# A change to a kernel

A Trainium2 kernel in raw Bass. Each change is traced through the code before it is run; then its result is given, and at the end why.

## The kernel

This version passes the check below. Parts that the changes do not touch are left out, as marked.

~~~python
def build_decoder(nc, t):
    from contextlib import ExitStack
    import concourse.bass as bass
    from concourse import mybir
    fp32, fp32r, i32 = mybir.dt.float32, mybir.dt.float32r, mybir.dt.int32
    ALU, ACT, AX = mybir.AluOpType, mybir.ActivationFunctionType, mybir.AxisListType.X
    NB, L, D = t["x"].shape
    P = 128
    H = L // 2
    DC = D // P
    DI = t["w_out"].shape[0]
    KB = DI // P
# ... lines 13 to 17 left out
    E, _, F = t["w1"].shape
# ... lines 19 to 24 left out
    QN = 4
    Q = NS // QN
    SLOTS = KB * Q
    SUB = QN * L
# ... lines 29 to 35 left out
    LAST = NB - 1
    EXP_SET, LN_SET, SILU_SET = "natural_log_exp_and_others", "natural_log", "silu_and_others"
    ctx = ExitStack()
    with ctx:
# ... lines 40 to 49 left out
        for name, n in (
            ("bc", 2 * NS * L), ("u", UB * SUB), ("delta", KB * L), ("dx", KB * L), ("xc", 2 * KB * L),
# ... lines 52 to 58 left out
        at = [0]
        def const(n):
            at[0] += n
            return cst[:, at[0] - n:at[0]]
        ident, ones = const(P), const(P)
        before = const(H)
# ... lines 65 to 67 left out
        iota16 = cst[:, at[0] - 3 * E:at[0] - E]
# ... lines 69 to 73 left out
        at[0] = 0
        def part(n):
            at[0] += n
            return small[:, at[0] - n:at[0]]
        a_neg = part(KB * NS)
        conv_w = part(KB * 4).rearrange("p (k w) -> p k w", k=KB)
        conv_b, _, d_skip, _ = part(KB), part(KB), part(KB), part(KB)
        norm_w, g_res = part(DC), part(DC)
# ... lines 82 to 86 left out
        x2e_last = sb("x2e_last", [H, 2, ROW])
        decay = sb("decay", [H + 1, 2, L])
        mask = sb("mask", [H, 2, NB])
        st = sb("st", [H, 6])
        routed = lambda e2: x2e_last if e2 == LAST else x2e
        ln = sb("ln", [H, 4, 9])
        cs = sb("cs", [H, 2, 5])
        onehot = sb("onehot", [H, 2, E])
        lg = sb("lg", [H, 2, 2, E])
        rt = sb("rt", [H, 4, 2])
        slot_i = sb("slot_i", [H, 2], i32)
        before_n = sb("before_n", [H, E])
        mst = sb("mst", [H, 6])
        mln = sb("mln", [H, 4])
        with nc.sbuf_tensor("arena", [P, size[0]], fp32) as arena:
            pass
        DIGITS = -(-PL // H) * NB * (L // 16 + 16)
        with nc.sbuf_tensor("up_to_rows", [P, plan["x_res"][0]], fp32), nc.sbuf_tensor("digits", [P, DIGITS], fp32) as digits:
            pass
        def flat(name):
            o, n = plan[name]
            return arena[:, o:o + n]
        bc = flat("bc").rearrange("p (w n l) -> p w n l", w=2, n=NS)
        u = flat("u").rearrange("p (k n l) -> p k n l", k=UB, n=QN)
        u_flat = flat("u").rearrange("p (k m) -> p k m", k=UB)
        delta = flat("delta").rearrange("p (k l) -> p k l", k=KB)
        dx = flat("dx").rearrange("p (k l) -> p k l", k=KB)
        xc = flat("xc").rearrange("p (w k l) -> p w k l", w=2, k=KB)
        gate = flat("gate").rearrange("p (w k l) -> p w k l", w=2, k=KB)
        xT = flat("xT").rearrange("p (c l) -> p c l", c=DC)
        xn = flat("xn").rearrange("p (c l) -> p c l", c=DC)
        w1p = flat("w1p").rearrange("p (k l) -> p k l", k=KB)
        sp3 = flat("sp3").rearrange("p (i k l) -> p i k l", i=2, k=2)
        w_in = flat("w_in").rearrange("p (c e) -> p c e", c=DC)
        w_out = flat("w_out").rearrange("p (k d) -> p k d", k=KB)
        w_x = flat("w_x").rearrange("p (k r) -> p k r", k=KB)
        w_xa = flat("w_xa").rearrange("p (c d) -> p c d", c=DC)
        x_res = flat("x_res").rearrange("p (h d) -> p h d", h=2)
        r = flat("r").rearrange("p (h d) -> p h d", h=2)
        hx = flat("hx").rearrange("p (h d) -> p h d", h=2)
        hT = flat("hT").rearrange("p (h c l) -> p h c l", h=2, c=DC)
        ctxt = flat("ctx").rearrange("p (c d) -> p c d", c=2)
        pl_i = arena[0:NB, plan["u"][0]:plan["u"][0] + PL].bitcast(i32)
        CH, HI, LO = -(-PL // H), L // 16, 16
        CB = CH * NB
        moe_at = [0]
        def moe(name, n):
            moe_at[0] += n
            return sb(name, [P, n])
        w1, w1_hi, w1_lo, w2, w2_hi, w2_lo = [[] for _ in range(6)]
        EARLY = 0
        NW = DC * GF * P
        for g in range(NG):
            with nc.sbuf_tensor(f"weights{g}", [P, 2 * NW], fp32) as as_loaded:
                pass
            for buf, (u1, u2) in ((as_loaded, (w1, w2)), (moe(f"weights_lo{g}", 2 * NW), (w1_lo, w2_lo)),
                                  (moe(f"weights_hi{g}", 2 * NW), (w1_hi, w2_hi))):
                u1.append(buf[:, 0:NW].rearrange("p (c f) -> p c f", c=DC))
                u2.append(buf[:, NW:2 * NW].rearrange("p (f d) -> p f d", f=GF))
            EARLY += moe_at[0] <= plan["gate"][0]
        xe_hi, xe_lo = [moe(f"xe_{part}", DC * CAP).rearrange("p (c n) -> p c n", c=DC) for part in ("hi", "lo")]
        HR = 4
        h_hi, h_lo = [moe(f"hidden_{part}", HR * CAP).rearrange("p (f n) -> p f n", f=HR) for part in ("hi", "lo")]
        xrow = [moe(f"xrow{k}", CM * ROW).rearrange("p (m d) -> p m d", m=CM) for k in range(2)]
        res = [moe(f"res{m}", D)[0:H] for m in range(CM)]
        oT = moe("results_T", DC * CAP).rearrange("p (c n) -> p c n", c=DC)
        assert moe_at[0] <= size[0] and EARLY and HR == GF and NW == GF * D
        r32 = lambda ap: ap.bitcast(fp32r)
        ids = sb("ids", [H, 2, CM], i32)
        pl_f = arena[0:NB, plan["u"][0] + SUB:plan["u"][0] + SUB + CH * H]
        pl_z = arena[0:NB, plan["delta"][0]:plan["delta"][0] + PL]
        o = plan["u"][0] + 2 * SUB
        above = arena[0:H, o:o + CB * (HI + 1)].rearrange("p (m n) -> p m n", m=CB)
        o += CB * (HI + 1)
        sixteenth, high, low = [arena[0:H, o + i * CB:o + (i + 1) * CB] for i in range(3)]
        counted = arena[0:HI, o + 3 * CB:o + 3 * CB + LO * NB]
        assert CH * H <= SUB and o + 3 * CB + LO * NB <= plan["u"][0] + plan["u"][1]
        is_high = digits[0:H, 0:CB * HI].rearrange("p (m n) -> p m n", m=CB)
        is_low = digits[0:H, CB * HI:CB * (HI + LO)].rearrange("p (m n) -> p m n", m=CB)
        pl_w = arena[0:NB, plan["u"][0]:plan["u"][0] + PL]
# ... lines 167 to 172 stand in the diff
        bc_dram = dram("bc_rows", (2, 2 * NS, L))
        mask_dram = dram("mask_rows", (L, NB))
        xe_dram = dram("expert_rows", (E * CAP, ROW))
        out_rows = t["out"].rearrange("b l d -> (b l) d")
        s_cst, s_small, s_win, s_winz, s_wx, s_wrest, s_pl, s_bidx, s_digit, s_rows, s_prefill = map(sem, (
            "cst_loaded", "small_loaded", "w_in_loaded", "w_in_z_loaded", "w_x_loaded", "rest_loaded", "patch_lens_loaded", "numbers_ready",
            "digit_step", "masks_stored", "slots_prefilled"))
        s_pat, s_plstep, s_mask, s_wxi, s_wz, s_wxa, s_a0, s_aneg = map(sem, (
            "prefill_pattern", "patch_step", "masks_loaded", "w_xi_scaled", "w_z_scaled", "w_xa_scaled", "a_exp", "a_ready"))
        xT_loaded, sq_ready, lnv_ready, rinv_ready, xn_ready = map(sem, (
            "xT_loaded", "sq_ready", "lnv_ready", "rinv_ready", "xn_ready"))
        w_full = [sem(f"work_full{k}") for k in range(4)]
        w_free = [sem(f"work_free{k}") for k in range(4)]
        tap_ready, cv_step, conv_done, xc_ready, gate_ready = map(sem, ("tap_ready", "conv_step", "conv_done", "xc_ready", "gate_ready"))
        bc_stored = sem("bc_stored")
        bc_loaded = [sem(f"bc_loaded{q}") for q in range(Q)]
        sp_step, sp_ready, dl_step, delta_done = map(sem, (
            "softplus_step", "softplus_ready", "delta_step", "delta_done"))
        decay_ready, u_ready, scan_done, p_ready, pooled_ready, sum_done, y_done, skip_ready, multiplied, y_plain = map(sem, (
            "decay_ready", "u_ready", "scan_done", "p_ready", "pooled_ready", "sum_done", "y_done", "skip_ready", "pooled_multiplied",
            "y_written_whole"))
        x_res_loaded, ctx_loaded, ctx_step, ctx_ready = map(sem, ("x_res_loaded", "ctx_loaded", "ctx_step", "ctx_ready"))
        g_exp = sem("depool_exp")
        mv_step, n1_step, n2_step, normed, token_set, hx_ready, out0_ready, out0_stored = map(sem, (
            "moments_step", "norm1_step", "norm2_step", "rows_normalised", "token_set", "hx_ready", "out0_ready", "out0_stored"))
        rt_step, ex_ready, scattered = map(sem, ("router_step", "router_exp_ready", "rows_scattered"))
        row_loaded = [sem("row_loaded0"), sem("row_loaded1")]
        w_loaded = [sem(f"weights_loaded{g}") for g in range(NG)]
        w_hi, w1_split, w2_split = map(sem, ("weights_hi", "w1_split", "w2_split"))
        t_full, t_hi, t_split, h_full, hid_hi, hid_split, h_used, o_full, o_copied, b_full, o_free = map(sem, (
            "xeT_full", "xeT_hi", "xeT_split", "hidden_full", "hidden_hi", "hidden_split", "hidden_used", "o_full", "o_copied", "rows_back", "o_free"))
        mm_step, me_step, ids_ready = map(sem, ("moe_moments_step", "moe_rstd_step", "ids_ready"))
        out_scattered = [sem("out_scattered0"), sem("out_scattered1")]
        last_clear = sem("last_rows_cleared")
        first_rows = [sem(f"first_rows{m}") for m in range(CM)]
        wait_kept = sem("wait_kept")
        def need(eng, s, value):
            if not isinstance(value, int) or value > 0:
                eng.wait_ge(s, value)
        def apart(eng):
            eng.sem_inc(wait_kept, 1)
        JOB_BANK = {"xi0": 0, "xi1": 1, "xi2": 0, "xi3": 1, "tx0": 1, "tx1": 0, "rt": 0, "rank": 1, "xp": 0, "out0": 0,
# ... lines 215 to 222 stand in the diff
        ACT_AT = {"norm2.0": 1, "tap0": 3, "drop0": 3.01, "norm2.1": 4, "tap1": 4.01, "tap2": 4.02, "tx0": 5, "tx1": 5.01,
                  "drop1": 6, "sq0": 7, "tap3": 8, "sq1": 9, "skip1": 9.01, "exp": 11, "silu": 11.01, "hx0": 12, "xp": 14,
                  "skip2": 15, "sp0": 16, "t0": 17, "sp1": 18, "z0": 19, "depool": 21, "z1": 23, "hx1": 23.01, "z2": 24,
                  "t1": 24.01, "sp2": 25, "skip3": 26, "z3": 27, "square": 27.01, "sp3": 28, "logs": 30, "skip0": 31}
        DVE_AT = {"norm21.0": 1, "norm21.1": 1.01, "norm21.2": 2, "conv0.1": 3, "conv0.2": 3.01, "conv0.3": 3.02,
                  "conv1.1": 4, "conv1.2": 4.01, "conv1.3": 4.02, "conv2.1": 4.03, "conv2.2": 4.04, "conv2.3": 4.05,
                  "gate3": 5, "best.0": 6, "best.1": 6.01, "best.2": 7, "best.3": 7.01, "best.4": 7.02, "conv3.1": 9,
                  "conv3.2": 9.01, "conv3.3": 9.02, "res0.0": 11, "res0.1": 11.01, "res0.2": 11.02, "gate0": 13,
                  "res1.0": 14, "chance.0": 14.01, "chance.1": 15, "res1.1": 15.01, "corr0": 16, "slots.0": 17,
                  "slots.1": 17.01, "slots.2": 17.02, "slots.3": 17.03, "corr1": 18, "res1.2": 20, "patches": 21,
                  "gate1": 24, "corr2": 25, "corr3": 28, "w_xa": 29, "gate2": 29.01, "norm20.0": 30, "norm20.1": 30.01,
                  "norm20.2": 30.02}
        POOL_AT = {"delta1": 4, "delta2": 4.01, "delta3": 12, "scatter": 24, "ctx": 30, "delta0": 32, "xn": 32.01}
        in_order = lambda names: {name: k for k, name in enumerate(names.split())}
        PE_FIRST = in_order("""xi0.0 xi0.1 xi1.0 xi1.1 xi2.0 xi2.1 xi3.0 xi3.1 counts z0.0 z0.1 xp dt0 dt1 dt2 dt3 ssq z1.0 z1.1 z2.0
                               z2.1 z3.0 z3.1 plain""")
        ACT_FIRST = in_order("""w_z tap0 tap1 tap2 tap3 silu z0 square xp sp0 sp1 sp2 sp3 z1 logs skip0 z2 z3""")
        DVE_FIRST = in_order("""conv0.1 conv0.2 conv0.3 conv1.1 conv1.2 conv1.3 conv2.1 conv2.2 conv2.3 conv3.1
                                conv3.2 conv3.3 counted corr0 corr1 corr2 corr3""")
        PE_LAST = {"tx0": 4, "tx1": 4.01, "rt": 4.02, "out0.0": 6, "out0.1": 7, "out0.2": 7.01, "out0.3": 7.02, "out1.0": 7.03,
                   "out1.1": 7.04, "out1.2": 9, "out1.3": 9.01, "t0": 12, "rank": 14, "t1": 16, "plug": 18, "xatt0.0": 18.01,
                   "xatt0.1": 19, "xatt0.2": 20.02, "xatt1.0": 20.03, "xatt1.1": 21, "xatt1.2": 22, "last0.0": 23, "last0.1": 24,
                   "last1.0": 25, "last1.1": 26, "last0.2": 28, "last1.2": 29, "next0": 30}
        ACT_LAST = {"norm2.0": 1, "drop0": 3.01, "norm2.1": 4, "tx0": 5, "tx1": 5.01, "drop1": 6, "sq0": 7, "sq1": 9, "skip1": 9.01,
                    "exp": 11, "silu": 11.01, "hx0": 13, "skip2": 15, "t0": 17, "hx1": 18, "t1": 19, "depool": 22,
                    "skip3": 26, "next2.0": 27, "next2.1": 29, "drop_next0": 29.5, "drop_next1": 30, "sq_next0": 31, "sq_next1": 31.01}
        DVE_LAST = {"norm21.0": 1, "norm21.1": 1.01, "norm21.2": 2, "gate3": 5, "best.0": 6, "best.1": 6.01, "best.2": 7, "best.3": 7.01,
                    "best.4": 7.02, "res0.0": 11, "res0.1": 11.01, "res0.2": 11.02, "gate0": 13, "res1.0": 14, "chance.0": 14.01,
                    "chance.1": 15, "res1.1": 15.01, "res1.2": 16, "slots.0": 17, "slots.1": 17.01, "slots.2": 17.02,
                    "slots.3": 17.03, "patches": 21, "gate1": 22, "norm20.0": 23, "norm20.1": 23.01,
                    "norm20.2": 23.02, "last1.0": 25, "last1.1": 25.01, "last1.2": 25.02, "gate2": 28}
        POOL_LAST = {"delta1": 4, "delta2": 4.01, "delta3": 12, "ctx": 16, "scatter": 22}
        PE_DRAIN = in_order("""plug out0.3 tx0 tx1 out1.3 rt.0 t0 rt xatt0.0 rank t1 xatt0.1 xatt0.2 xatt1.0 xatt1.1 xatt1.2""")
        ACT_DRAIN = in_order("""tx0 depool tx1 hx0 t0 hx1 exp t1 w1_hi""")
        ACT_END = in_order("""norm2.0 drop0 w2_hi tx0 norm2.1 tx1 exp drop1""")
        DVE_DRAIN = in_order("""gate3 patches res0.0 res0.1 res0.2 res1.0 res1.1 res1.2 best.0 best.1 best.2 best.3 best.4
                                chance.0 chance.1 slots.0 slots.1 slots.2 slots.3 norm20.0 norm20.1 norm20.2 w1_lo""")
# ... lines 260 to 266 stand in the diff
                 "plug": -1, "out0": -1, "out1": -1, "t0": -1, "t1": -1, "xatt0": -1, "xatt1": -1,
                 "tx0": -2, "tx1": -2, "rt": -2, "rank": -2}
        FULL0, FIRST = 2, -2
        bank_of = {n: k for k, names in enumerate(BANKS) for n in names}
        jobs_of = {s: [[n for n in names if 0 <= s + AHEAD[n] < NB] for names in BANKS] for s in range(FIRST, NB + 2)}
        first_jobs = sorted(sum(jobs_of[-1], []), key=lambda j: FIRST_PART(PE_FIRST, j))
        jobs_of[-1] = [first_jobs[k::4] for k in range(4)]
        jobs_of[LAST] = [sorted(names, key=lambda j: FIRST_PART(PE_LAST, j)) for names in jobs_of[LAST]]
        jobs_of[NB] = [["out0", "t0", "xatt0"], ["out1", "t1", "xatt1"], ["tx0", "plug", "rt"], ["tx1", "rank"]]
        jobs_of[NB + 1] = [["rt"], ["rank"], ["tx1"], ["tx0"]]
        base_of = {FIRST: [0] * len(BANKS)}
        for s in range(FIRST, NB + 2):
            base_of[s + 1] = [n + len(names) for n, names in zip(base_of[s], jobs_of[s])]
        def job(step, name):
            k = bank_of[name]
            if isinstance(step, int):
                k = next(k for k in range(4) if name in jobs_of[step][k])
                return k, base_of[step][k] + jobs_of[step][k].index(name)
            m = len(BANKS[k])
            return k, step * m + (base_of[FULL0][k] + BANKS[k].index(name) - FULL0 * m)
        def job_full(eng, step, name):
            k, before_it = job(step, name)
            eng.wait_ge(w_full[k], before_it + 1)
            return job_bank[k], w_free[k]
        def job_copied(eng, step, name):
            k, before_it = job(step, name)
            eng.wait_ge(w_free[k], before_it + 1)
        def jobs_copied(eng, step, names):
            for k in range(4):
                order = jobs_of[step][k] if isinstance(step, int) else BANKS[k]
                mine = [n for n in order if n in names]
                if mine:
                    job_copied(eng, step, mine[-1])
        def squared(step):
            return gate[:, 1, 0:DC, :] if isinstance(step, int) and step == -1 else xn
        def stages(step):
            if isinstance(step, int):
                return 0 <= step + 2 < NB, 0 <= step + 1 < NB, 0 <= step < NB, 0 <= step - 1 < NB, 0 <= step - 2 < NB
            return True, True, True, True, True
        POOLED = tuple(range(1, SLOTS - Q, 4))
        MADE = SLOTS - len(POOLED)
        ADDED = (5, 9, 13, 17)
        made = lambda s: s + 1 - sum(p <= s for p in POOLED)
        pooled = lambda s: sum(p <= s for p in POOLED)
        def product_made(eng, b, s):
            if s in POOLED:
                eng.wait_ge(pooled_ready, b * len(POOLED) + pooled(s))
            else:
                need(eng, p_ready, b * MADE + made(s))
        NEVER = 10 ** 6
        def run_steps(eng, body):
            for s in range(FIRST, FULL0):
                body(s, s % 2)
            for s in range(FULL0, LAST - 3):
                body(s, s % 2)
            for s in range(LAST - 3, NB + 2):
                body(s, s % 2)
        assert (LAST - 3 - FULL0) % 2 == 0
        def woven(side, main, scan, after=None):
            due = next(side, NEVER)
            for s in range(SLOTS):
                if scan:
                    main(s)
                while due < s + 1:
                    due = next(side, NEVER)
                if scan and after:
                    after(s)
            while due < NEVER:
                due = next(side, NEVER)
        def together(at, *parts):
            due = [next(part, None) for part in parts]
            while any(due):
                first = min((i for i, name in enumerate(due) if name), key=lambda i: at[due[i]])
                yield at[due[first]]
                due[first] = next(parts[first], None)
        decays = [ring[:, 0, 0:SUB], ring[:, 1, 0:SUB]]
        block = ctx.enter_context(nc.Block())
        @block.sync
        def _(sp):
            sp.dma_start(cst[:], t["cst"]).then_inc(s_cst, 16)
# ... lines 347 to 362 left out
            def body(b, par):
                pre, pro, scan, epi, tail = stages(b)
# ... lines 365 to 370 left out
                if pro:
                    job_copied(sp, b, "xp")
# ... lines 373 to 376 left out
                if scan:
                    if epi:
                        job_copied(sp, b, "out1")
                        apart(sp)
                    sp.dma_start(x_res[0:H], t["x"].rearrange("b (h p) d -> b p h d", p=H)[b]).then_inc(x_res_loaded, 16)
                if pro:
                    sp.wait_ge(bc_stored, nxt * 16 + 16)
                    apart(sp)
                    for q in range(Q):
                        if scan:
# ... lines 387 to 393 left out
                if scan:
                    if epi:
                        k, n = job(b, "xatt1")
# ... lines 397 to 450 left out
        def _(act):
# ... lines 452 to 474 left out
            def routed_rows(e, h):
# ... lines 476 to 486 left out
                if h == 0:
                    if e == LAST:
# ... lines 489 to 510 left out
            def logs(b):
                pre, pro = stages(b)[0:2]
                nc.scalar.preload_act_table_set(LN_SET)
                if pro:
# ... lines 515 to 569 left out
            def gates(b, par):
                pre, pro, scan = stages(b)[0:3]
                nc.scalar.preload_act_table_set(SILU_SET)
                if scan:
                    job_copied(act, b - 1, "z3")
                    nc.scalar.activation(gate[:, par], gate[:, par], ACT.Silu).then_inc(gate_ready, 1)
                if pro:
                    jobs_copied(act, b, ("xi0", "xi1", "xi2", "xi3"))
# ... lines 578 to 582 left out
            def z_copied(b, par, j):
                if j == 0 and stages(b)[3]:
                    k, n = job(b, "out1")
# ... lines 586 to 592 left out
            def side(b, par):
                pre, pro, scan, epi, tail = stages(b)
# ... lines 595 to 607 left out
                def routing():
# ... lines 609 to 612 left out
                    job_copied(act, b, "rt")
# ... lines 614 to 626 left out
                def channels():
                    yield "xp"
                    need(act, bc_stored, nxt * 16)
                    bank, free = job_full(act, b, "xp")
                    nc.scalar.activation(dbl[:], bank[0:3 * R, 0:L], ACT.Identity, bias=one_row[0:3 * R]).then_inc(free, 1)
                def steps():
# ... lines 633 to 635 left out
                def gate_inputs():
# ... lines 637 to 657 left out
                def next_rows():
                    yield "square"
                    act.wait_ge(xT_loaded, (b + 2) * 16 + 16)
                    if scan and pro:
                        k, n = job(b, "z3")
# ... lines 663 to 674 left out
                return together(ACT_FIRST if first else ACT_LAST if b == LAST else ACT_DRAIN if b == NB else ACT_END if b == NB + 1 else ACT_AT, *(part() for part, there in (
                    (lambda: rows("norm2.", e2), tail and b != NB), (lambda: rows("next2.", e), b == LAST), (routing, tail),
                    (lambda: dropped("drop", e2), tail and b != NB), (lambda: dropped("drop_next", e), b == LAST),
                    (taps, pro), (silus, pro or scan), (channels, pro), (steps, pro), (gate_inputs, pro), (residuals, epi),
                    (context, epi), (lambda: context_rows("sq", e), epi and b != NB), (lambda: context_rows("sq_next", b), b == LAST),
                    (depool, epi), (next_rows, pre), (logarithms, pre or pro), (weights, first), (skips, scan), (first_skip, pro),
# ... lines 681 to 748 left out
        def _(pool):
# ... lines 750 to 762 left out
            def side(b, par):
                pre, pro, scan, epi, tail = stages(b)
# ... lines 765 to 791 left out
                def next_rows():
                    yield "xn"
                    pool.wait_ge(rinv_ready, b + 3)
                    if pro:
                        k, n = job(b, "z3")
# ... lines 797 to 799 left out
                return together(POOL_LAST if b == LAST else POOL_DRAIN if not scan and not pre else POOL_AT, *(part() for part, there in (
                    (late_steps, scan), (first_steps, pro), (scatter, tail), (context, epi), (next_rows, pre)) if there))
# ... lines 802 to 840 left out
        def _(dve):
# ... lines 842 to 859 left out
            numbers = ring[0:H, 0, 0:CB]
# ... lines 861 to 875 left out
            def tokens_counted():
                dve.wait_ge(s_bidx, 2)
                nc.vector.tensor_scalar(counted.rearrange("p (l b) -> p b l", b=NB), ring[0:HI, 1, 0:NB * LO].rearrange("p (b l) -> p b l", b=NB),
# ... lines 879 to 934 left out
            def best_expert(b, e2, n):
                yield "best.0"
                bank, free = job_full(dve, b, "rt")
                both = lambda i: bank[0:H, i * 2 * E:(i + 1) * 2 * E].rearrange("p (h e) -> p h e", h=2)
                logits, at_best, place, first = both(0), both(1), both(2), bank[0:H, 6 * E:6 * E + 2]
                nc.vector.tensor_reduce(rt[:, 0, :], logits, AX, ALU.max).then_inc(rt_step, 1)
                yield "best.1"
                dve.wait_ge(rt_step, n + 1)
                best = rt[:, 0, :].unsqueeze(2).to_broadcast([H, 2, E])
                nc.vector.tensor_tensor(at_best, logits, best, ALU.is_ge).then_inc(rt_step, 1)
# ... lines 945 to 953 left out
                nc.vector.tensor_scalar(rt[:, 1, :], first, float(CAP), None, ALU.mult).then_inc(rt_step, 1)
                nc.vector.tensor_tensor(lg[:, 0], logits, best, ALU.subtract).then_inc(free, 1)
            def chance(e2, n):
                yield "chance.0"
                dve.wait_ge(ex_ready, e2 + 1)
                nc.vector.tensor_reduce(rt[:, 2, :], lg[:, 1], AX, ALU.add).then_inc(rt_step, 1)
                yield "chance.1"
                dve.wait_ge(rt_step, n + 7)
                if e2 < LAST:
                    need(dve, scattered, e2 * 32)
                nc.vector.reciprocal(routed(e2)[:, :, D], rt[:, 2, :]).then_inc(rt_step, 1)
            def slots_of(b, n):
# ... lines 966 to 977 left out
                nc.vector.tensor_tensor(rt[:, 3, :], place[:, 0], rt[:, 1, :], ALU.add).then_inc(rt_step, 1)
                yield "slots.3"
                if b - 2 == LAST:
                    dve.wait_ge(scattered, LAST * 32)
                dve.wait_ge(rt_step, n + 13)
                nc.vector.tensor_tensor(slot_i[:], place[:, 1], rt[:, 3, :], ALU.add).then_inc(free, 1)
# ... lines 984 to 994 left out
            def side(b, par):
                pre, pro, scan, epi, tail = stages(b)
# ... lines 997 to 1016 left out
                def routing():
# ... lines 1018 to 1039 left out
                return together(DVE_FIRST if first else DVE_LAST if b == LAST else DVE_DRAIN if b == NB else DVE_END if b == NB + 1 else DVE_AT, *(part() for part, there in (
                    (last_gate, epi), (gates, scan), (rows, tail and b != NB), (last_rows, b == LAST), (expert_weights, b >= NB), (convolutions, pro), (routing, tail), (residuals, epi),
                    (corrections, pro), (patched, epi), (all_masks, first), (context_weights, isinstance(b, int) and b == 0)) if there))
# ... lines 1043 to 1139 left out
        def _(pe):
            def start_job(step, name):
                k, n = job(step, name)
# ... lines 1143 to 1146 left out
            def transposes(step, name, src):
                bank, full = start_job(step, name)
                for c in range(DC):
                    last = nc.tensor.transpose(bank[:, c * H:(c + 1) * H], src[:, c * P:(c + 1) * P], ident[0:H, 0:H])
# ... lines 1151 to 1168 left out
            def dt_project(step, j):
                bank, full = start_job(step, f"dt{j}")
                job_copied(pe, step, "xp")
# ... lines 1172 to 1175 left out
            def out_project(step, par, h, pairs, name="out"):
                for j in pairs:
# ... lines 1178 to 1182 left out
                    k, n = job(step, f"out{h}")
# ... lines 1184 to 1211 left out
                last.then_inc(full, 1)
            def patches_to_here(b, e):
                bank, full = start_job(b, "plug")
                if e == 0:
                    pe.wait_ge(s_mask, 16)
                for c in range(2):
                    last = nc.tensor.matmul(bank[0:H, 0:L], mask[:, c, e:e + 1].to_broadcast([H, H]), upto[0:H, c, :],
                                            start=(c == 0), stop=(c == 1))
                last.then_inc(full, 1)
            def logits(b, halves):
                if 0 in halves:
                    start_job(b, "rt")
                k, n = job(b, "rt")
                for h in halves:
                    job_copied(pe, b, f"tx{h}")
                    for c in range(DC):
                        last = nc.tensor.matmul(job_bank[k][0:H, h * E:(h + 1) * E], hT[:, h, c, :], wr[:, c, :],
                                                start=(c == 0), stop=(c == DC - 1))
                if 1 in halves:
                    last.then_inc(w_full[k], 1)
            def ranks(b, e2):
                bank, full = start_job(b, "rank")
                pe.wait_ge(rt_step, e2 * 13 + 5)
                cols = bank[0:H, 0:3 * E].rearrange("p (i e) -> p i e", i=3)
                nc.tensor.matmul(cols, ident[0:H, 0:H], before_n[:].unsqueeze(1).to_broadcast([H, 3, E]), start=True, stop=False)
                nc.tensor.matmul(cols[:, 0:2], before[0:H, :], onehot[:], start=False, stop=False)
                nc.tensor.matmul(cols[:, 1:3], ones[0:H, 0:H], onehot[:, 0:1, :].to_broadcast([H, 2, E]), start=False, stop=False)
                nc.tensor.matmul(cols[:, 2], ones[0:H, 0:H], onehot[:, 1], start=False, stop=True).then_inc(full, 1)
            def channels(b, nxt, par):
                bank, full = start_job(b, "xp")
                if isinstance(b, int) and b == -1:
                    pe.wait_ge(s_wx, 16 * 2)
                pe.wait_ge(xc_ready, nxt + 1)
                for k in range(KB):
                    last = nc.tensor.matmul(bank[0:3 * R, 0:L], w_x[:, k, :], xc[:, 1 - par, k, :],
                                            start=(k == 0), stop=(k == KB - 1))
                last.then_inc(full, 1)
            def squares(b):
                bank, full = start_job(b, "ssq")
                pe.wait_ge(sq_ready, b + 3)
                for c in range(DC):
                    last = nc.tensor.matmul(bank[:, 0:L], ones, squared(b)[:, c, :], start=(c == 0), stop=(c == DC - 1))
                last.then_inc(full, 1)
            def rows_turned(step, e2, h):
                pe.wait_ge(normed, e2 * 2 + (h + 1))
                transposes(step, f"tx{h}", routed(e2)[:, h])
            def side(b, par):
                pre, pro, scan, epi, tail = stages(b)
                nxt, e, e2 = b + 1, b - 1, b - 2
                def inputs():
                    for j in range(PAIRS):
                        yield from in_project(b, f"xi{j}", j, 0)
                def gate_inputs():
                    for j in range(PAIRS):
                        yield from in_project(b, f"z{j}", j, 1)
                def tokens():
                    yield "counts"
                    pe.wait_ge(s_digit, 6)
                    for row in range(NB):
                        for c in range(CH):
                            n = c * NB + row
                            last = nc.tensor.matmul(ring[0:HI, 1, row * LO:(row + 1) * LO], r32(is_high[:, n, :]), r32(is_low[:, n, :]),
                                                    start=(c == 0), stop=(c == CH - 1))
                    last.then_inc(s_bidx, 1)
                def plain():
                    yield "plain"
                    for j in range(2):
                        pe.wait_ge(w_free[2 + j], len(jobs_of[-1][2 + j]))
                        apart(pe)
                        nc.tensor.matmul(yb[j][:, 0:2 * L], ident, w_in[:, 0, 0:2 * L], start=True, stop=True).then_inc(y_plain, 1)
                def steps():
                    yield "xp"
                    channels(b, nxt, par)
                    for j in range(PAIRS):
                        yield f"dt{j}"
                        dt_project(b, j)
                def routing():
                    for h in range(b == NB, 2):
                        yield f"tx{h}"
                        rows_turned(b, e2, h)
# ... lines 1292 to 1302 stand in the diff
                    yield "next0"
                    rows_turned(NB, e, 0)
# ... lines 1305 to 1310 stand in the diff
                def patches():
                    yield "plug"
                    patches_to_here(b, e)
                def context():
                    for h in range(2):
                        yield f"t{h}"
                        pe.wait_ge(hx_ready, e * 2 + (h + 1))
                        transposes(b, f"t{h}", hx[0:H, h])
                    for h in range(2):
                        yield from cross(b, h)
                def next_rows():
# ... lines 1322 to 1328 stand in the diff
            def body(b, par):
                def main(s):
                    k, q = s // Q, s % Q
                    o = yb[(k // 2) % 2][:, (k % 2) * L:(k % 2 + 1) * L]
                    if q == 0:
                        if k % 2 == 0:
                            pe.wait_ge(skip_ready, b * PAIRS + (k // 2 + 1))
                            apart(pe)
                    if s + 1 in ADDED:
                        return
                    product_made(pe, b, s)
                    for i in range(QN):
                        last = nc.tensor.matmul(o, ident, u[:, u_of(b, s), i, :], start=False, stop=(q == Q - 1 and i == QN - 1),
                                                skip_group_check=True)
                    last.then_inc(sum_done, 2 if s in ADDED else 1)
                woven(side(b, par), main, stages(b)[2])
            pe.wait_ge(s_cst, 16)
            pe.wait_ge(s_plstep, 4)
            for c in range(CH):
                last = nc.tensor.transpose(ring[0:H, 0, c * NB:(c + 1) * NB], pl_f[:, c * H:(c + 1) * H], ident[0:NB, 0:NB])
            last.then_inc(s_bidx, 1)
            run_steps(pe, body)
            def three_passes(out, pairs, first, stop):
                n = 3 * len(pairs)
                k = 0
                for lhs, lhs_lo, rhs, rhs_lo in pairs:
                    for a, b in ((lhs, rhs), (lhs, rhs_lo), (lhs_lo, rhs)):
                        last = nc.tensor.matmul(out, r32(a), r32(b), start=(first and k == 0), stop=(stop and k == n - 1))
                        k += 1
                return last
            def hidden(e, f):
                g, cols = f // GF, slice(f % GF * P, (f % GF + 1) * P)
                if f % GF == 0:
                    pe.wait_ge(w1_split, e * NG + (g + 1))
                if f >= 2 or not isinstance(e, int) or e > 0:
                    pe.wait_ge(hid_split, e * FK + (f - 1))
                three_passes(h_bank[f % 2][:, 0:CAP], [(w1_hi[g][:, c, cols], w1_lo[g][:, c, cols], xe_hi[:, c, :], xe_lo[:, c, :])
                                                       for c in range(DC)], True, True).then_inc(h_full, 1)
            def results(e, f):
                g, later = f // GF, not isinstance(e, int) or e > 0
                if f % GF == 0:
                    pe.wait_ge(w2_split, e * NG + (g + 1))
                pe.wait_ge(hid_split, e * FK + (f + 1))
                if f == 0 and later:
                    pe.wait_ge(o_copied, e * DC)
                for c in range(DC):
                    cols = slice(c * P, (c + 1) * P)
                    last = three_passes(o_bank[c][:, 0:CAP], [(w2_hi[g][:, f % GF, cols], w2_lo[g][:, f % GF, cols], h_hi[:, f % HR, :],
                                                               h_lo[:, f % HR, :])], f == 0, f == FK - 1)
                    if f == FK - 1:
                        last.then_inc(o_full, 1)
                if f < FK - 1:
                    last.then_inc(h_used, 1)
            def rows_back(e, m):
                if m == 0:
                    pe.wait_ge(o_copied, e * DC + DC)
                if m >= 2:
                    pe.wait_ge(o_free, e * CM + (m - 1))
                for c in range(DC):
                    last = nc.tensor.transpose(t_bank[m % 2][0:H, c * P:(c + 1) * P], oT[:, c, m * H:(m + 1) * H], ident)
                last.then_inc(b_full, 1)
            def take_row(e, par, m):
                if isinstance(e, int) and e == 0:
                    pe.wait_ge(first_rows[m], 16)
                else:
                    pe.wait_ge(row_loaded[par], (e - par) * 8 + 16 * par)
                if m >= 2 and (not isinstance(e, int) or e >= 1):
                    pe.wait_ge(t_split, e * CM + (m - 1))
                elif not isinstance(e, int) or e >= 2:
                    pe.wait_ge(o_free, e * CM + (m + 3 - 2 * CM))
                for c in range(DC):
                    last = nc.tensor.transpose(turned_in(e, m)[:, c * H:(c + 1) * H], xrow[par][0:H, m, c * P:(c + 1) * P], ident[0:H, 0:H])
                last.then_inc(t_full, 1)
            def expert(e, par):
                later = not isinstance(e, int) or e > 0
                for m in range(CM):
                    take_row(e, par, m)
                    if later and m % 2:
                        results(e - 1, FK - 2 + m // 2)
                pe.wait_ge(t_split, e * CM + CM)
# ... lines 1409 to 1425 left out
def kernel(**inputs):
# ... lines 1427 to 1430 left out
    g = {k: np.asarray(v) for k, v in inputs.items()}
    NB, L, D = g["x"].shape
    P, H, E, R = 128, L // 2, g["L0_ffn_Wr"].shape[1], g["L0_attn_dt_proj_w"].shape[1]
# ... lines 1434 to 1477 left out
~~~

## The check

Each version is built for the chip and then run in the instruction-level simulator with its race detector on. The run must end, and the outputs must be finite and agree with the reference within bounds. A version can fail by a data race, a semaphore race, a deadlock, NaN or inf, wrong values, a read of memory that it has not written, or a refusal by the build. The simulator fills memory that was never written with NaN and refuses most reads of bytes that still belong to an earlier tile.

## Change 1, to the kernel above

~~~diff
--- before.py
+++ after.py
@@ -167,6 +167,7 @@
         ring = ctx.enter_context(nc.psum_tensor("ring", [P, 2, 1024], fp32))
         yb = [ctx.enter_context(nc.psum_tensor(f"y{i}", [P, 512], fp32)) for i in range(2)]
         wb = [ctx.enter_context(nc.psum_tensor(f"work{i}", [P, 512], fp32)) for i in range(2)]
+        unread = ring[:, 0, SUB:SUB + P]
         o_bank = [ring[:, 0, 0:512], ring[:, 0, 512:1024], ring[:, 1, 0:512], ring[:, 1, 512:1024]]
         job_bank, h_bank, t_bank = wb + yb, wb, yb
         turned_in = lambda e, m: (t_bank + h_bank)[m] if isinstance(e, int) and e == 0 else t_bank[m % 2]
@@ -215,8 +216,8 @@
                     "out1": 1, "dt0": 0, "dt1": 0, "dt2": 1, "dt3": 0, "z0": 1, "z1": 0, "z2": 1, "z3": 0, "t0": 1, "t1": 0,
                     "plug": 1, "ssq": 1, "xatt0": 0, "xatt1": 1}
         PE_AT = {"xi0.0": 0, "xi0.1": 0.01, "xi1.0": 0.02, "xi1.1": 1, "xi2.0": 1.01, "xi2.1": 1.02, "tx0": 4, "tx1": 4.01,
-                 "rt": 4.02, "xi3.0": 4.03, "xi3.1": 4.04, "out0.0": 6, "out0.1": 7, "out0.2": 7.01, "out0.3": 7.02,
-                 "out1.0": 7.03, "out1.1": 7.04, "out1.2": 9, "out1.3": 9.01, "xp": 10, "dt0": 11, "t0": 12, "dt1": 14,
+                 "xi3.0": 4.02, "rt.0": 4.03, "xi3.1": 4.04, "rt": 4.05, "out0.0": 6, "out0.1": 7, "out0.2": 7.01, "out0.3": 7.02,
+                 "busy0": 12.01, "busy1": 13.99, "out1.0": 7.03, "out1.1": 7.04, "out1.2": 9, "out1.3": 9.01, "xp": 10, "dt0": 11, "t0": 12, "dt1": 14,
                  "rank": 14.01, "z0.0": 15, "z0.1": 15.01, "z1.0": 15.02, "plug": 17, "z1.1": 20, "z2.0": 20.01,
                  "z2.1": 20.02, "t1": 20.03, "dt2": 21, "z3.0": 23, "z3.1": 23.01, "dt3": 25, "ssq": 26, "xatt0.0": 27,
                  "xatt0.1": 27.01, "xatt0.2": 27.02, "xatt1.0": 27.03, "xatt1.1": 32, "xatt1.2": 32.01}
@@ -260,7 +261,7 @@
         DVE_END = in_order("""norm21.0 norm21.1 norm21.2 w2_lo best.0 best.1 best.2 best.3 best.4 chance.0 chance.1
                               slots.0 slots.1 slots.2 slots.3""")
         POOL_DRAIN = in_order("""ctx scatter""")
-        FIRST_PART = lambda at, job: at[job if job in at else job + ".0"]
+        FIRST_PART = lambda at, job: at[job + ".0" if job + ".0" in at else job]
         BANKS = tuple(tuple(sorted((j for j in JOB_BANK if JOB_BANK[j] == k), key=lambda j: FIRST_PART(PE_AT, j))) for k in range(4))
         AHEAD = {"ssq": 2, "xi0": 1, "xi1": 1, "xi2": 1, "xi3": 1, "xp": 1, "dt0": 1, "dt1": 1, "dt2": 1, "dt3": 1,
                  "z0": 1, "z1": 1, "z2": 1, "z3": 1,
@@ -1292,11 +1293,11 @@
                         if e2 == LAST and h == 0:
                             yield f"tx{h}"
                             logits(b, (0,))
-                    if b == NB:
+                    if b != LAST and b != NB + 1:
                         yield "rt.0"
                         logits(b, (0,))
                     yield "rt"
-                    logits(b, (1,) if b >= NB else (0, 1))
+                    logits(b, (0, 1) if b == LAST else (1,))
                     yield "rank"
                     ranks(b, e2)
                 def next_routing():
@@ -1305,6 +1306,11 @@
                 def outputs():
                     for h in range(2):
                         yield from out_project(b, par, h, range(PAIRS))
+                def busy():
+                    for part, n in ((0, 3), (1, 4)):
+                        yield f"busy{part}"
+                        for i in range(n):
+                            nc.tensor.matmul(unread, ident, ident, start=True, stop=True)
                 def last_outputs():
                     for h in range(2):
                         yield from out_project(b, par, h, (PAIRS - 1,))
@@ -1322,7 +1328,7 @@
                     yield "ssq"
                     squares(b)
                 return together(PE_FIRST if pro and not scan else PE_LAST if b == LAST else PE_DRAIN if not scan and not pre else PE_AT, *(part() for part, there in (
-                    (inputs, pro), (gate_inputs, pro), (steps, pro), (routing, tail), (outputs, epi and b != NB), (last_outputs, b == NB),
+                    (inputs, pro), (gate_inputs, pro), (steps, pro), (routing, tail), (outputs, epi and b != NB), (last_outputs, b == NB), (busy, scan and pro and epi),
                     (lambda: out_project(NB, 1 - par, 0, range(PAIRS - 1), "last"), b == LAST),
                     (lambda: out_project(NB, 1 - par, 1, range(PAIRS - 1), "last"), b == LAST), (next_routing, b == LAST), (patches, epi),
                     (context, epi), (next_rows, pre), (tokens, isinstance(b, int) and b == -1), (plain, isinstance(b, int) and b == -1)) if there))
~~~

### Trace

1. Hunks in the diff's order.
   - `unread = ring[:, 0, SUB:SUB + P]` is a new view of the PSUM tensor `ring`.
   - `PE_AT`: xi3.0 moves to 4.02, `rt.0` is new at 4.03, `rt` moves from 4.02 to 4.05. `busy0` at 12.01 and `busy1` at 13.99 are new.
   - `FIRST_PART` now prefers the name with ".0".
   - `routing()` yields `rt.0` for every tail step except LAST and NB+1. `logits` halves become (0, 1) at LAST and (1,) elsewhere.
   - `busy()` adds 3 + 4 matmuls into `unread`, with no wait and no increment.
   - The part list gains `(busy, scan and pro and epi)`.

2. Does the new `FIRST_PART` change the bank order inconsistently? `BANKS` holds job names. The only job with both forms in `PE_AT` is rt, giving 4.03 (rt.0). Bank 0 runs xi0 0, xi2 1.01, tx1 4.01, rt 4.03, out0 6. Bank 1 runs xi1 0.02, xi3 4.02, and tx0 has `JOB_BANK` 1 at 4. The order in bank 1 is xi1, tx0, xi3, and the PE starts them in that order. Both sides take their counts from `job()`, so fills and frees stay paired. In `PE_LAST` rt has only the plain form. At NB and NB+1 the job lists are written out by hand. This agrees.

3. Are the halves of `logits` complete and started once?
   - Step 2 (first tail step): `rt.0` calls `logits(b, (0,))`, which runs `start_job`. Then `rt` calls (1,), which skips `start_job` and increments `w_full`.
   - A middle step is the same.
   - LAST: no rt.0, and (0, 1) starts and fills once.
   - NB: rt.0 and then (1,), as before.
   - NB+1: half 0 comes inside the tx loop, then (1,), as before.

   Each step gives one fill. Every name yielded has a key: `rt.0` is in `PE_AT` and in `PE_DRAIN`, and LAST does not yield it.

4. Can the split of rt lose partial sums? Half 0 writes columns 0:E and half 1 writes E:2E of one work bank. By the Trainium skill's PSUM page, `start` on half 1 clears written-bits of the bank, not data. Half 0 has finished its chain over c by then, and nothing adds to it. Between them xi3.1 writes bank 1 of the work banks, another bank. DVE reads rt only after `w_full`, which half 1 raises. This closes.

5. Does the PE order create a cycle? xi3.0 needs the tx0 copy of bank 1. ACT copies tx0 at 5 and tx1 at 5.01, after taps that need earlier jobs. `rt.0` needs the tx0 copy and its bank's earlier jobs xi2 and tx1 to be copied. `rt` needs the tx1 copy. None of the printed waits before ACT's tx0 or tx1 asks for xi3 or rt of the same step. ACT's `silu` waits for xi jobs at 11.01, later than both. The remaining ACT lines are left out, but the printed ones show no cycle.

6. Operands of the busy matmuls. `ident` is [128, 128] fp32, and PE waits `s_cst` 16 before `run_steps`. The output is P = 128 fp32 columns, 512 bytes. L is not printed. `decay = sb("decay", [H + 1, 2, L])` has H+1 partitions, so H is at most 127 and L at most 254. Rows are always handled in two halves of H, which suggests L above 128. `CH, HI, LO = -(-PL // H), L // 16, 16` suggests a multiple of 16. With L = 192 as an example, SUB = 768, and `unread` is columns 768:896 of 1024. It is inside the tensor and inside one bank (512 to 1023). Legal for the engine.

7. Who else uses that bank? `decays = [ring[:, 0, 0:SUB], ring[:, 1, 0:SUB]]`. A bank is 512 fp32, so `ring[:, 0]` is two banks: 0:512 and 512:1024. With L = 192, `decays[0]` covers 0:768, hence columns 512:768 of the second bank. `unread` covers 768:896 of the same bank, on all four quadrants. The elements are disjoint but the bank is one. `o_bank` also names `ring[:, 0, 512:1024]` as one bank.

8. When are the decays live? During every scan step the slots alternate the two ring halves: the names `decay_ready`, `u_ready` and `scan_done` describe a producer filling a decay and a consumer scanning with it. The bodies are left out, but GpSimd and DMA cannot touch PSUM and PE's printed slot loop writes only `yb`, so ScalarE and VectorE are the users. With 4·KB slots of the scan, half 0 is written or read for much of the step.

9. What orders the busy matmuls against them? `busy()` holds no `wait_ge`. Its neighbours on the PE are the t0 transposes at 12 before busy0, and dt1 at 14 after busy1. Those waits (`hx_ready`, `job_copied` of xp) concern other data. In slots 12 and 13, PE passes `product_made(pe, b, s)` for earlier products. That proves an earlier product was made, but ScalarE may then be writing the next decay and VectorE reading another. Nothing holds ScalarE or VectorE off while the seven matmuls run.
   - Step 1 is the first with scan, pro and epi, so the matmuls run there.
   - A middle step repeats them.
   - LAST has no pro, so none run.

10. Does disjointness of columns save it? The Trainium skill's PSUM page states that two engines on one bank and quadrant collide even at disjoint columns, and that guards must go by bank. For the decays to stay out of this bank, SUB would have to be 512 or less, that is L ≤ 128. The split into halves of H makes that unlikely, though the shape is not printed.

11. Could the busy writes spoil values instead? `start=True` clears bits only in that ring bank. The `yb` accumulation with `start=False` lies in other banks. Later expert results in `o_bank` begin with `f == 0` as the start. No value depends on the cleared bits.

12. Weighing: the rt split holds throughout. The certain weak place is `unread`, a TensorE write without any wait into the bank that also holds the tail of `decays[0]` during an active scan. The forecast is a reported PSUM bank conflict at an early full step. The remaining doubt is the unprinted L and the exact moment of the decay accesses.

Verdict before the run: it fails with a data race (chance of passing: 23 in 100).

### Result

The version failed with a data race.

~~~text
PsumBankConflict: PSUM bank conflict (core 0): PE WRITE(ring) and the earlier Activation WRITE(ring) both use PSUM bank 1, partitions 0-31, and nothing orders them: the earlier instruction is Activation instruction #316 and engine PE is only synchronized with Activation instructions through #306.
Prior Instruction I-1333 : ACT Activation out=[dt.float32@ring_set+672:[[2048, 128], [1, 224]]] in=[dt.float32@arena_set+13440:[[48896, 128], [1, 224]], 0, dt.float32@small_set+67:[[200, 128], [1, 1]], 0] func=ActivationFunctionType.Exp  update:S[decay_ready]++1
Current Instruction I-15499 :  PE Matmult out=[dt.float32@ring_set+896:[[2048, 128], [1, 128]]] in=[dt.float32@cst_sb_set:[[890, 128], [1, 128]], dt.float32@cst_sb_set:[[890, 128], [1, 128]]] start_tensor_calc=True stop_tensor_calc=True tile_size=(128, 128) tile_position=(0, 0) 
~~~

## Trying a fix

Steps 7 to 10 found it: PE's `ring_set+896` shares bank 1 with Activation's `ring_set+672` write of 224 columns; PE knows only #306, not #316. A repair needs a bank PE already owns: after slot 8's `skip_ready` wait, `yb[1]`, without clearing its bits.

~~~diff
--- before.py
+++ after.py
@@ -168,5 +168,5 @@
         yb = [ctx.enter_context(nc.psum_tensor(f"y{i}", [P, 512], fp32)) for i in range(2)]
         wb = [ctx.enter_context(nc.psum_tensor(f"work{i}", [P, 512], fp32)) for i in range(2)]
-        unread = ring[:, 0, SUB:SUB + P]
+        unread = yb[1][:, 2 * L:512]
         o_bank = [ring[:, 0, 0:512], ring[:, 0, 512:1024], ring[:, 1, 0:512], ring[:, 1, 512:1024]]
         job_bank, h_bank, t_bank = wb + yb, wb, yb
@@ -1308,8 +1308,8 @@
                         yield from out_project(b, par, h, range(PAIRS))
                 def busy():
-                    for part, n in ((0, 3), (1, 4)):
+                    for part, n in ((0, 6), (1, 8)):
                         yield f"busy{part}"
                         for i in range(n):
-                            nc.tensor.matmul(unread, ident, ident, start=True, stop=True)
+                            nc.tensor.matmul(unread, ident, ident[:, 0:512 - 2 * L], start=False, stop=False, skip_group_check=True)
                 def last_outputs():
                     for h in range(2):
~~~

In slots 12 and 13 PE is summing pair 1 in `yb[1]`, and later `sum_done` increments follow the busy matmuls. Columns 448 to 511 hold no y value, and `start=False` preserves the bits of the running sums. `plain` cleared the spare columns' bits, so the first write overwrites. The risks are a left-out user of `yb[1]` and a second fault in the rt split; both look small. Twice as many matmuls make up for half the width. Chance of passing: 85 in 100.

The patched version passed the check.

The run confirms that the `yb[1]` writes raise no conflict and that the kept `rt` split passes in simulation; the patched version was not run on a chip. The patch cures the fault and keeps all seven matmuls' worth of columns, as fourteen narrower ones. "A repair needs a bank PE already owns" is too strong: ordering in the old bank would also serve. In slot 12 PE issues no slot matmul, because `if s + 1 in ADDED` returns; the sum of pair 1 is merely open there. The placing of slot 8 and the bank's other users rest on left-out lines.

## Why change 1 failed

The Trainium skill's PSUM page gives the deciding rule: TensorE and ScalarE must be kept apart by bank and quadrant, so disjoint columns give no protection. Before the change, no PE matmul of the printed scan steps wrote to this bank; the printed slot loop sums into `yb`.

The failing version was not run on a chip, but its results there could be wrong. The skill page measures a TensorE write against a ScalarE write at disjoint columns as raising `PSUM_COLLISION`, with a colliding ScalarE write mostly dropped. Decays would then be wrong, if the two overlap in time.

The trace in hindsight. Steps 7 to 9 decided it: one bank shared by `unread` and the tail of `decays[0]`, and no wait in `busy()`. Step 9 has one false statement, "In slots 12 and 13, PE passes `product_made(pe, b, s)`": `ADDED` holds 13, so at s = 12 `if s + 1 in ADDED` returns first, and of these two slots only 13 waits for a product. The finding does not depend on it.

The result settles L as 224, so the example of 192 (SUB 768) was a stand-in, and the doubt of step 10 is closed. The decay writer, inferred in step 8 with the bodies left out, is ScalarE. Step 5 rested partly on unprinted ACT lines; the patched version keeps the `rt` split and passes.

To carry over. When a matmul, filler or not, is pointed at spare PSUM columns, divide the column range by the 512 fp32 of a bank and list every other engine using that bank on the same 32-partition quadrants. Unread columns give no protection without an ordering wait.
